# A change to a kernel

A Trainium2 kernel in raw Bass. Each change is traced through the code before it is run; then its result is given, and at the end why.

## The inputs

From the reference program:

~~~python
kernel_name = 'mk_seq_preln_d1_jaxref_r8_d3a063'
~~~

The reference program's inputs, by name, type and shape:

~~~text
L0_attn_hidden_states: float32 [16, 256, 128]
L0_attn_attn_norm_w: float32 [128]
L0_attn_Wq: float32 [128, 64]
L0_attn_Wk: float32 [128, 64]
L0_attn_Wv: float32 [128, 128]
L0_attn_Wg: float32 [128, 128]
L0_attn_Wgk1: float32 [128, 16]
L0_attn_Wgk2: float32 [16, 64]
L0_attn_bgk2: float32 [64]
L0_attn_gnorm_w: float32 [32]
L0_attn_Wo: float32 [128, 128]
L0_attn_mlp_norm_w: float32 [128]
L0_attn_W_gate: float32 [128, 352]
L0_attn_W_up: float32 [128, 352]
L0_attn_W_down: float32 [352, 128]
L0_ffn_ew: float32 [6, 3]
L0_ffn_act_w: float32 [6]
L0_ffn_We: float32 [20, 128, 128]
L0_ffn_be: float32 [20, 128]
L0_ffn_Wq: float32 [6, 128, 128]
L0_ffn_Wk: float32 [6, 128, 128]
L0_ffn_Wv: float32 [6, 128, 128]
L0_ffn_Wo: float32 [6, 128, 128]
L0_ffn_ln_g: float32 [128]
L0_ffn_ln_b: float32 [128]
~~~

## The kernel

This version passes the check below. Parts that the changes do not touch are left out, as marked.

~~~python
from contextlib import ExitStack
import numpy as np
import concourse.bass as bass
from concourse import mybir
ALU = mybir.AluOpType
ACT = mybir.ActivationFunctionType
AX_X = mybir.AxisListType.X
F32 = mybir.dt.float32
F32R = mybir.dt.float32r
U32 = mybir.dt.uint32
P = 128
D = 128
BATCH, T = 16, 256
TILES = BATCH * T // P
LN_EPS, RMS_EPS, FFN_LN_EPS = 1e-5, 1e-6, 1e-6
GH, DK, DV, CHUNK = 4, 16, 32, 64
QK = GH * DK
GATE_NORM = 16.0
RANK = 16
MLP = 352
MT = 3
MROWS = [128, 128, MLP - 256]
TPI = 4
TOK = TPI * P
ITERS = TILES // TPI
BPI = TOK // T
NODES, MAX_PREV, EDGES = 6, 5, 20
H, DH = 8, 16
PAIRS = H // 2
KT = T // P
LIVE = 4
STEPS = NODES * LIVE
GROUPS = BATCH // LIVE
GCOL = 4
VW = 32
PARTS = 3
ROWS = PARTS * 32
UNITS = PAIRS * KT
AT = dict(pv1=2, qk=8, rawT=11, v=14, ctxT=14, proj=17, pv0=23, a_raw=5, a_qk=11, a_v=23, a_ctxT=14, a_node=23, d_ctx=11, f0=23, a_f=5)
S_LEAD, MAX_LEAD, EXP_LEAD = 3, 2, 1
EARLY = 2
PROBS = 2
PE_SWAP = 0
SBANK = (0, 1, 7)
ACT_UNITS = (1, 3, 6)
STACK_DMAS = PARTS * 3
def graph():
    out, at = [], 0
    for c in range(NODES):
        n = min(c + 1, MAX_PREV)
        s = c - n
        out.append(dict(e=(at + n - 1, at, at + n // 2), src=(c - 1, s, s + n // 2)))
        at += n
    return out
GRAPH = graph()
LOGS = "natural_log_exp_and_others"
GATE_BANK, UP_BANK = (6, 7, 6), (6, 7, 7)
class Event:
    def __init__(self, sem, place, events):
        self.sem, self.place, self.events = sem, place, events
    def at(self, n):
        return n * self.events + self.place
C_ID, C_CUM, C_MASK, C_MEAN, C_HEAD, C_STATE, C_END = 0, 128, 256, 768, 896, 900, 1028
def constants():
    c = np.zeros((P, C_END), np.float32)
    i = np.arange(P)
    c[:, C_ID:C_ID + P] = np.eye(P)
    causal = (i[:, None] <= i[None, :]) & (i[:, None] // CHUNK == i[None, :] // CHUNK)
    c[:, C_CUM:C_CUM + P] = causal
    c[:, C_MASK:C_MASK + GH * P] = np.tile(causal, (1, GH))
    c[:, C_MEAN:C_MEAN + P] = (i[:, None] // DV == i[None, :] // DV) / DV
    r = np.arange(QK)
    c[:QK, C_HEAD:C_HEAD + GH] = r[:, None] // DK == np.arange(GH)[None, :]
    c[:QK, C_STATE:C_STATE + P] = r[:, None] // DK == i[None, :] // DV
    return c
def build(nc, a, consts, out):
    ds = bass.ds
    with ExitStack() as ctx:
        def sb(name, shape, dt=F32):
            return ctx.enter_context(nc.sbuf_tensor(name, shape, dt))
        def sem(name):
            return ctx.enter_context(nc.semaphore(name))
        bank = [ctx.enter_context(nc.psum_tensor(f"bank{n}", [P, 512], F32)) for n in range(8)]
        def quads(n):
            return bank[n][:, :].rearrange("p (t d) -> p t d", t=4)
        cst = sb("cst", [P, C_END])
        ident = cst[:, C_ID:C_ID + P]
        cum = cst[:, C_CUM:C_CUM + P]
        causal = cst[:, C_MASK:C_MASK + GH * P].bitcast(U32)
        mean_dv = cst[:, C_MEAN:C_MEAN + P]
        head_mask = cst[0:QK, C_HEAD:C_HEAD + GH]
        state_mask = cst[0:QK, C_STATE:C_STATE + P]
        xall = sb("xall", [P, TILES, D])
        xT = sb("xT", [P, TILES * P])
        wa = sb("wa", [P, 2 * QK + 2 * D])
        wz = sb("wz", [P, QK])
        wo = sb("wo", [P, D])
        wgu = sb("wgu", [P, 2, MLP])
        wd = sb("wd", [P, MT, D])
        bgk = sb("bgk", [P, QK])
        eps_col = sb("eps_col", [P, 1])
        one_col = sb("one_col", [P, 1])
        cols = sb("cols", [P, 3])
        w_res = sb("w_res", [P, NODES, D])
        w_fold = sb("w_fold", [P, NODES, 3, D])
        w_out = sb("w_out", [P, NODES, D])
        bcol = sb("bcol", [P, NODES, 3])
        nb5 = sb("nb5", [P, D])
        lng = sb("lng", [P, 2, D])
        scal = sb("scal", [P, NODES * 4])
        kz = [sb(f"kz{b}", [ROWS, H, T], F32R) for b in range(LIVE)]
        qs = [sb(f"qs{b}", [ROWS, PAIRS, T], F32R) for b in range(LIVE)]
        hl = [sb(f"hl{n}", [P, 2, 2 * T], F32R) for n in range(2)]
        x0T = sb("x0T", [P, LIVE, T])
        qk = [sb(f"qk{n}", [P, 2 * T])[:, :] for n in range(2)]
        parts = nc.dram_tensor("parts", (LIVE, P, 2, 2 * T), F32, kind="Internal").ap()
        UW = 16908
        region = sb("region", [P, UW])
        def carver():
            at = [0]
            def carve(*dims, rows=P):
                n = int(np.prod(dims))
                v = region[0:rows, at[0]:at[0] + n]
                at[0] += n
                assert at[0] <= UW, at[0]
                if len(dims) == 2:
                    v = v.rearrange("p (a b) -> p a b", a=dims[0])
                elif len(dims) == 3:
                    v = v.rearrange("p (a b c) -> p a b c", a=dims[0], b=dims[1])
                return v
            return carve, at
        carve, _ = carver()
        xn = carve(TPI, D)
        xs = carve(TPI)
        hh = carve(TPI, D)
        hT = carve(TOK)
        zb = carve(TPI, QK)
        za = carve(TPI, QK)
        gl = carve(TPI, QK)
        ebq = carve(TOK, rows=QK)
        ebk = carve(TOK, rows=QK)
        qe = carve(TOK, rows=QK)
        ke = carve(TOK, rows=QK)
        qbd = carve(GH, TOK, rows=QK)
        vsb = carve(TPI, D)
        sg = carve(TOK)
        keT = carve(TPI, QK)
        am = carve(TPI, GH * P)
        kvs = carve(BPI, 3, D, rows=QK)
        osb = carve(TOK)
        sq = carve(TOK)
        uu = carve(TOK)
        x2 = carve(TPI, D)
        nn = carve(TPI, D)
        x1n = carve(TPI, D)
        nT = carve(TOK)
        eg = carve(2, TOK)
        hid = carve(MT, TOK)
        st = carve(TPI, 6)
        mv = carve(2, TPI)
# ... lines 161 to 174 left out
        carve, at = carver()
        at[0] = 0
# ... lines 177 to 183 left out
        wgk1 = carve(RANK)
        wgk1T = carve(P, rows=RANK)
        wgk2 = carve(QK, rows=RANK)
        nb5w = carve(D)
        carve, _ = carver()
# ... lines 189 to 199 left out
        fmv = carve(KT)
        fsm = carve(3, KT)
        fve = carve(KT)
        fr = carve(KT)
        frt = carve(3, KT)
        def names(text):
            return {n: sem(n) for n in text.split()}
        def chain(name, events):
            one, events = sem(name), events.split()
            return {e: Event(one, k + 1, len(events)) for k, e in enumerate(events)}
        L = names("x_in const_in wa_in gk_in wo_in mlp_in cols_in nodew_in scal_in ln_in")
        S = names("wz_ok wa_ok wfirst_ok we_t we_c fold_ps fold_ok be_t be_c "
                  "bias_w w_out_ok am0 eps_ok one_ok zero_ok prep_a prep_d")
        A = names("xn_ok h_ok hT_ps hT_ok z_ps b_ps eb_ok q_ps k_ps qe_ok ke_ok qbd_ok "
                  "v_ps v_ok g_ps eg_ok sg_ok keT_ps keT_ok kv_ps am_ok "
                  "n_ok nT_ps nT_ok gate_ps up_ps eg2_ok si_ok hid_ok y_ps res_ok x1_ok xn2_ok "
                  "xT_ps xT_ok t1_ok xa_ok")
        B = names("qk_ps v_ps2 qk_ok hi_ok lo_ok vals_ok s_ps max_ok exp_ok pT_ps pT_act pT_dve pv_ok "
                  "node_ok vones fy_free out_stored")
        A.update(chain("ln1", "bn1 sm1 sd1 mv1 ve_ok rl ra rb rc rstd1_ok"))
        A.update(chain("rms2", "ve2_ok r2l r2a r2b r2c rstd2_ok"))
        A.update(chain("ln2", "bn2 sm2 sd2 mv2 ve3_ok r3l r3a r3b r3c rstd3_ok"))
        B.update(chain("fin", "fin_read fbn fsm fsd fve_ok frl fra frb frc frd fr_ok fc_ok fyn_ok fg_ok fb_ok"))
        A.update(chain("logsig", "zb_ok za_ok e_ok l_ok gl_ok"))
        A.update(chain("state", "kvs_ok s2_ok s3_ok"))
        A.update(chain("outs", "o_ps o_ok"))
# ... lines 226 to 235 left out
        def col(v):
            return v.rearrange("(d a) -> d a", a=1)
        def slots(eng, body):
            for n in range(-1, 3):
                body(*(m if m >= 0 else None for m in (n + 1, n, n - 1, n - 2)))
            with eng.Fori(3, ITERS - 1) as n:
                body(n + 1, n, n - 1, n - 2)
            for n in range(ITERS - 1, ITERS + 2):
                body(*(m if m < ITERS else None for m in (n + 1, n, n - 1, n - 2)))
        LAST = STEPS * GROUPS
        def node_slots(eng, body, tail=4):
            def run(base, m):
                def step(off):
                    k = m - off
                    if isinstance(base, int):
                        n = base * STEPS + k
                        if n < 0 or n >= LAST:
                            return None
                        return Step(n // STEPS, n % STEPS)
                    return Step(base + k // STEPS, k % STEPS)
                body(step)
# ... lines 257 to 264 left out
            def __init__(self, it, m):
                self.it, self.m, self.c, self.b = it, m, m // LIVE, m % LIVE
                self.n2 = m % 2
            def count(self, per=1, plus=0):
                return self.it * (STEPS * per) + (self.m * per + plus)
            def number(self):
                return self.count()
            def early(self):
                return isinstance(self.it, int) and self.it == 0 and self.m < EARLY
            def nodes(self):
                return self.it * ((NODES - 1) * LIVE) + min(self.m + 1, (NODES - 1) * LIVE)
            def finals(self):
                return self.it * LIVE + max(0, self.m + 1 - (NODES - 1) * LIVE)
            def back(self, k):
                if self.m >= k:
                    return Step(self.it, self.m - k)
                if isinstance(self.it, int) and self.it == 0:
                    return None
                return Step(self.it - 1, self.m - k + STEPS)
            def stacks(self):
                return self.it * (16 * STACK_DMAS * NODES) + 16 * STACK_DMAS * (self.c + 1)
        def early_steps(f, i, k, j):
            if i is None and k is not None and isinstance(k, int) and k == ITERS - 1:
                return [Step(0, m) for m in range(EARLY)]
            return []
        def ahead(step, u):
            return step(2 - u // UNITS), u % UNITS
        def score_bank(s, u):
            return bank[SBANK[(s.m * UNITS + u) % len(SBANK)]]
        def copy_unit(eng, x, u):
            pr, qt = u // KT, u % KT
            eng.wait_ge(B["pT_ps"], x.count(UNITS, u + 1))
            last = x.back(1)
            if last is not None and u in (0, 1, UNITS // 2, UNITS // 2 + 1):
                eng.wait_ge(B["pv_ok"], last.count(2, 2 * u // UNITS + 1))
            to = probT[:, 2 * pr:2 * pr + 2, :].rearrange("p h (k q) -> p h k q", k=KT)[:, :, :, qt * P:(qt + 1) * P]
            src = bank[2 + u % 2][:, :].rearrange("p (h k q) -> p h k q", h=2, k=KT)
            if u in ACT_UNITS:
                eng.activation(to, src, ACT.Copy).then_inc(B["pT_act"], 1)
            else:
                eng.tensor_copy(to, src).then_inc(B["pT_dve"], 1)
        def copies(s, upto, eng):
            mine = [u for u in range(UNITS) if (u in ACT_UNITS) == (eng == "act")]
            return s.count(len(mine), sum(u < upto for u in mine))
        def update(bb, c):
            at = (bb * 2 + c // 2) * D
            return bank[[3, 1][c % 2]][0:QK, at:at + D]
        block = ctx.enter_context(nc.Block())
        @block.sync
        def _(sp):
            sp.dma_start(cst[:, :], consts).then_inc(L["const_in"], 16)
            sp.dma_start(wo_raw, a["L0_ffn_Wo"].rearrange("c d n -> d c n")).then_inc(L["nodew_in"], 16)
            sp.dma_start(be_rows, a["L0_ffn_be"]).then_inc(L["nodew_in"], 16)
            sp.dma_start(cols[:, 0:1], col(a["L0_attn_attn_norm_w"])).then_inc(L["cols_in"], 16)
            sp.dma_start(cols[:, 1:2], col(a["L0_attn_mlp_norm_w"])).then_inc(L["cols_in"], 16)
            for h in range(GH):
                sp.dma_start(cols[DV * h:DV * h + DV, 2:3], col(a["L0_attn_gnorm_w"])).then_inc(L["cols_in"], 16)
            sp.dma_start(wa[:, 0:QK], a["L0_attn_Wq"]).then_inc(L["wa_in"], 16)
            sp.dma_start(wa[:, QK:2 * QK], a["L0_attn_Wk"]).then_inc(L["wa_in"], 16)
            sp.dma_start(wa[:, 2 * QK:2 * QK + D], a["L0_attn_Wv"]).then_inc(L["wa_in"], 16)
            sp.dma_start(wa[:, 2 * QK + D:], a["L0_attn_Wg"]).then_inc(L["wa_in"], 16)
            sp.dma_start(wo[:, :], a["L0_attn_Wo"]).then_inc(L["wo_in"], 16)
            sp.dma_start(wgu[:, 0, :], a["L0_attn_W_gate"]).then_inc(L["mlp_in"], 16)
# ... lines 328 to 333 left out
            def phase(step):
# ... lines 335 to 337 left out
                if isinstance(s.it, int) and s.it == 0 and s.m < LIVE:
                    sp.wait_ge(S["zero_ok"], s.b + 1)
                sp.wait_ge(B["lo_ok"], s.count(1, 1))
                sp.dma_start(parts[s.b], hl[s.n2][:, :, :].bitcast(F32)).then_inc(stored[s.n2], 16)
                sp.wait_ge(stored[s.n2], s.it * (16 * STEPS // 2) + 16 * (s.m // 2 + 1))
                for blk in range(PARTS):
                    kp, qp = blk % 2, blk // 2
                    rows = blk * 32
                    for odd in range(2):
                        src = parts[s.b, :, kp, 0:T].rearrange("(j s r) t -> s r j t", j=PAIRS, s=2)[odd]
                        sp.dma_start(kz[s.b][rows + 16 * odd:rows + 16 * odd + 16, odd::2, :].bitcast(F32), src)\
                            .then_inc(stacked[s.b], 16)
                    src = parts[s.b, :, qp, T:2 * T].rearrange("(j r) t -> r j t", j=PAIRS)
                    sp.dma_start(qs[s.b][rows:rows + 32, :, :].bitcast(F32), src).then_inc(stacked[s.b], 16)
            node_slots(sp, phase)
        @block.gpsimd
        def _(pool):
            pool.dma_start(scal[:, 0:18], a["L0_ffn_ew"].rearrange("a b -> (a b)").partition_broadcast(P)).then_inc(L["scal_in"], 16)
            pool.dma_start(scal[:, 18:24], a["L0_ffn_act_w"].partition_broadcast(P)).then_inc(L["scal_in"], 16)
            pool.dma_start(lng[:, 0, :], a["L0_ffn_ln_g"].partition_broadcast(P)).then_inc(L["ln_in"], 16)
            pool.dma_start(lng[:, 1, :], a["L0_ffn_ln_b"].partition_broadcast(P)).then_inc(L["ln_in"], 16)
            for b in range(LIVE):
                pool.memset(kz[b][:, :, :].bitcast(F32), 0.0).then_inc(S["zero_ok"], 1)
            pool.memset(eps_col[:, :], RMS_EPS).then_inc(S["eps_ok"], 1)
            pool.memset(one_col[:, :], 1.0).then_inc(S["one_ok"], 1)
            pool.wait_ge(S["prep_a"], 1)
            pool.wait_ge(S["prep_d"], 1)
            pool.memset(am, 0.0).then_inc(S["am0"], 1)
            def first(f, i, k, j):
                if k is not None:
                    pool.wait_ge(A["sg_ok"], k + 1)
                    pool.wait_ge(A["sq_ok"].sem, A["sq_ok"].at(k))
                    pool.tensor_tensor(osb, osb, sg, ALU.mult).then_inc(A["t1_ok"], 1)
                if i is not None:
                    if k is not None:
                        pool.wait_ge(A["x2_ok"].sem, A["x2_ok"].at(k))
                    pool.wait_ge(A["h_ok"], i + 1)
                    pool.tensor_tensor(xn, hh, xs.unsqueeze(2).to_broadcast([P, TPI, D]), ALU.mult).then_inc(A["xn_ok"], 1)
                if k is not None:
                    pool.wait_ge(A["rstd2_ok"].sem, A["rstd2_ok"].at(k))
                    pool.tensor_tensor(nn, x2, rr2.unsqueeze(2).to_broadcast([P, TPI, D]), ALU.mult).then_inc(A["n_ok"], 1)
                if k is not None:
                    tiles = xall[:, ds(TPI * k, TPI), :]
                    pool.tensor_tensor(tiles, x2, tiles, ALU.add).then_inc(A["res_ok"], 1)
                if f is None and i is not None:
                    pool.wait_ge(A["xT_ok"], -(-LIVE // BPI))
                    for b in range(LIVE):
                        pool.dma_start(x0T[:, b, :], xT[:, T * b:T * b + T]).then_inc(x0_in[b], 16)
                for s in early_steps(f, i, k, j):
                    split(s)
            def split(s):
                pool.wait_ge(B["qk_ok"], s.count(1, 1))
                old = s.back(2)
                if old is not None:
                    pool.wait_ge(stored[s.n2], old.it * (16 * STEPS // 2) + 16 * (old.m // 2 + 1))
                pool.tensor_tensor(hl[s.n2][:, 0, :], qk[s.n2], one_col[:, :].to_broadcast([P, 2 * T]), ALU.mult)\
                    .then_inc(B["hi_ok"], 1)
                pool.wait_ge(B["hi_ok"], s.count(1, 1))
                pool.tensor_tensor(hl[s.n2][:, 1, :], qk[s.n2], hl[s.n2][:, 0, :].bitcast(F32), ALU.subtract)\
                    .then_inc(B["lo_ok"], 1)
            pool.wait_ge(S["one_ok"], 1)
            slots(pool, first)
            pool.wait_ge(A["xT_ok"], ITERS)
# ... lines 401 to 405 left out
            def phase(step):
# ... lines 407 to 409 left out
                if z is not None:
# ... lines 411 to 432 left out
                    pool.wait_ge(B["fr_ok"].sem, B["fr_ok"].at(f))
                    pool.tensor_tensor(fy, fy, fmv.unsqueeze(2).to_broadcast([P, KT, D]), ALU.subtract).then_inc(B["fc_ok"].sem, 1)
                    pool.wait_ge(B["fc_ok"].sem, B["fc_ok"].at(f))
                    pool.tensor_tensor(fy, fy, fr.unsqueeze(2).to_broadcast([P, KT, D]), ALU.mult).then_inc(B["fyn_ok"].sem, 1)
# ... lines 437 to 458 left out
        def _(act):
# ... lines 460 to 465 left out
                              a["L0_ffn_" + w].rearrange("c d n -> d c n")).then_inc(L["nodew_in"], 16)
            act.wait_ge(S["gk1_t"].sem, S["gk1_t"].at(0))
            act.activation(wgk1T, bank[6][0:RANK, 0:P], ACT.Copy).then_inc(S["gk1_c"].sem, 1)
            act.wait_ge(S["be_t"], 1)
            act.activation(beT, bank[7][:, 0:EDGES], ACT.Copy).then_inc(S["be_c"], 1)
            for c in range(NODES):
                act.wait_ge(S["we_t"], c + 1)
                if c >= 2:
                    act.wait_ge(S["fold_ps"], c - 1)
                act.activation(weT[:, c % 2, :], bank[c % 2][:, 0:3 * D], ACT.Copy).then_inc(S["we_c"], 1)
            act.wait_ge(S["prep_d"], 1)
            act.copy(cols[:, 0:1], cols[:, 0:1]).then_inc(S["prep_a"], 1)
            act.preload_act_table_set(LOGS)
            def first(f, i, k, j):
                if i is not None:
                    act.wait_ge(A["qe_ok"], i + 1)
                    for h in range(GH):
                        n = act.activation(qbd[:, h, :], qe, ACT.Copy, scale=head_mask[:, h:h + 1])
                    n.then_inc(A["qbd_ok"], 1)
                    act.wait_ge(A["keT_ps"], i + 1)
                    act.activation(keT, bank[2][:, 0:TPI * QK].rearrange("p (t k) -> p t k", t=TPI), ACT.Copy).then_inc(A["keT_ok"], 1)
                if k is not None:
                    act.wait_ge(A["x2_ok"].sem, A["x2_ok"].at(k))
                    for t in range(TPI):
                        n = act.activation(nn[:, t, :], x2[:, t, :], ACT.Square, accum_out=ss[:, t:t + 1])
                    n.then_inc(A["ss_ok"].sem, 1)
                    inverse_root(ve2, rr2, k, "ve2_ok", "r2l", "r2a")
                if f is not None:
# ... lines 494 to 499 left out
                if i is not None:
                    act.wait_ge(A["g_ps"], i + 1)
                    act.activation(sg, bank[0][:, :], ACT.Tanh, scale=0.5).then_inc(A["eg_ok"], 1)
                if j is not None:
                    gate_tanh(j, 2)
# ... lines 505 to 509 left out
                if f is not None:
                    act.wait_ge(A["hT_ps"], f + 1)
                    act.activation(hT, bank[5][:, :], ACT.Copy).then_inc(A["hT_ok"], 1)
                act.preload_act_table_set(LOGS)
                if f is not None:
                    act.wait_ge(A["za_ok"].sem, A["za_ok"].at(f))
                    act.activation(za, za, ACT.Exp).then_inc(A["e_ok"].sem, 1)
                    act.wait_ge(A["e_ok"].sem, A["e_ok"].at(f))
                    act.activation(za, za, ACT.Ln, bias=1.0).then_inc(A["l_ok"].sem, 1)
                if i is not None:
                    act.wait_ge(A["o_ps"].sem, A["o_ps"].at(i))
                    act.activation(osb, bank[0][:, :], ACT.Copy).then_inc(A["o_ok"].sem, 1)
                    act.wait_ge(A["o_ok"].sem, A["o_ok"].at(i))
                    act.activation(sq, osb, ACT.Square).then_inc(A["sq_ok"].sem, 1)
                if j is not None:
                    inverse_root(ve3, rr3, j, "ve3_ok", "r3l", "r3a")
                if i is not None:
                    act.wait_ge(S["eps_ok"], 1)
                    act.wait_ge(A["ms_ps"].sem, A["ms_ps"].at(i))
                    act.activation(sq, bank[5][:, :], ACT.Ln, bias=eps_col[:, 0:1]).then_inc(A["msl_ok"].sem, 1)
                    act.wait_ge(A["msl_ok"].sem, A["msl_ok"].at(i))
                    act.activation(sq, sq, ACT.Exp, scale=-0.5).then_inc(A["rstd_ok"].sem, 1)
                if f is not None:
                    act.wait_ge(A["b_ps"], f + 1)
                    act.activation(ebq, bank[1][0:QK, :], ACT.Exp, scale=1.0 / GATE_NORM)
                    act.activation(ebk, bank[1][0:QK, :], ACT.Exp, scale=-1.0 / GATE_NORM).then_inc(A["eb_ok"], 1)
                    act.wait_ge(A["v_ps"], f + 1)
                    act.activation(vsb, quads(4), ACT.Copy).then_inc(A["v_ok"], 1)
                if j is not None:
                    act.wait_ge(A["xT_ps"], j + 1)
                    act.activation(xT[:, ds(j * TOK, TOK)], bank[7][:, :], ACT.Copy).then_inc(A["xT_ok"], 1)
            def inverse_root(v, r, n, ready, log, done, sems=A, scale=1.0):
                act.wait_ge(sems[ready].sem, sems[ready].at(n))
                act.activation(r, v, ACT.Ln, scale=scale).then_inc(sems[log].sem, 1)
                act.wait_ge(sems[log].sem, sems[log].at(n))
                act.activation(r, r, ACT.Exp, scale=-0.5).then_inc(sems[done].sem, 1)
            def copy_qk(s, src):
                act.wait_ge(B["qk_ps"], s.count(1, 1))
                old = s.back(2)
                if old is not None:
                    act.wait_ge(B["lo_ok"], old.count(1, 1))
                act.activation(qk[s.n2][:, 0:T], src[:, 0:T], ACT.Identity, bias=bcol[:, s.c, 1:2])
                act.activation(qk[s.n2][:, T:2 * T], src[:, T:2 * T], ACT.Identity, bias=bcol[:, s.c, 0:1]).then_inc(B["qk_ok"], 1)
            def gate_tanh(j, m):
                act.wait_ge(A["gate_ps"], j * MT + m + 1)
                if m == 2:
                    act.wait_ge(A["hid_ok"], j * MT + m - 1)
                act.activation(eg[0:MROWS[m], m % 2, :], bank[GATE_BANK[m]][0:MROWS[m], :], ACT.Tanh, scale=0.5).then_inc(A["eg2_ok"], 1)
            slots(act, first)
            act.preload_act_table_set(LOGS)
# ... lines 560 to 593 left out
            def exps(s, u):
                if s is None:
                    return
                act.wait_ge(B["max_ok"], s.count(UNITS, u + 1))
                back = s.count(UNITS, u - PROBS + 1)
                if not (isinstance(back, int) and back < 1):
                    act.wait_ge(B["pT_ps"], back)
                for k in range(2):
                    i = act.activation(prob[u % PROBS][:, k, :], score_bank(s, u)[:, k * T:(k + 1) * T], ACT.Exp, bias=mx[s.n2][:, u, k:k + 1])
                i.then_inc(B["exp_ok"], 1)
            node_slots(act, phase)
        @block.vector
        def _(dve):
            def scale_q(c):
                return scal[:, 3 * c:3 * c + 1]
# ... lines 609 to 621 left out
            for c in range(NODES):
                dve.tensor_scalar(w_res[:, c, :], we_raw[:, GRAPH[c]["e"][0], :], scale_q(c), None, ALU.mult)
                k = dve.tensor_scalar(w_out[:, c, :], wo_raw[:, c, :], scal[:, 18 + c:19 + c], None, ALU.mult)
            k.then_inc(S["w_out_ok"], 1)
            for c in range(NODES):
                dve.wait_ge(S["fold_ps"], c + 1)
# ... lines 628 to 640 left out
            for c in range(NODES):
                e = GRAPH[c]["e"][0]
                k = dve.tensor_tensor(bprod[:, c, 3:4], beT[:, e:e + 1], scale_q(c), ALU.mult)
            k.then_inc(S["bias_w"], 1)
            dve.wait_ge(S["bo_ps"].sem, S["bo_ps"].at(0))
            dve.tensor_tensor(bcol[:, :, 2:3], bank[5][:, 0:NODES].unsqueeze(2), scal[:, 18:24].unsqueeze(2), ALU.mult)\
                .then_inc(S["bo_ok"].sem, 1)
            dve.wait_ge(S["bo_ok"].sem, S["bo_ok"].at(0))
            dve.wait_ge(S["bias_w"], 1)
            dve.tensor_tensor(bcol[:, :, 2:3], bcol[:, :, 2:3], bprod[:, :, 3:4], ALU.add).then_inc(S["bias_f"].sem, 1)
            dve.wait_ge(S["bias_f"].sem, S["bias_f"].at(0))
            dve.tensor_copy(nb5w, bcol[:, NODES - 1, 2:3].to_broadcast([P, D])).then_inc(S["nb_b"].sem, 1)
            dve.wait_ge(S["nb_ps"].sem, S["nb_ps"].at(0))
            dve.tensor_copy(nb5[:, :], bank[6][:, 256:256 + D]).then_inc(S["prep_d"], 1)
            dve.wait_ge(S["prep_a"], 1)
            def first(f, i, k, j):
                if k is not None:
                    dve.wait_ge(A["t1_ok"], k + 1)
                    dve.wait_ge(A["rstd_ok"].sem, A["rstd_ok"].at(k))
                    dve.tensor_tensor(uu, osb, sq, ALU.mult).then_inc(A["u_ok"].sem, 1)
                if i is not None:
                    dve.wait_ge(A["eb_ok"], i + 1)
                    dve.wait_ge(A["q_ps"], i + 1)
                    dve.tensor_tensor(qe, bank[2][0:QK, :], ebq, ALU.mult).then_inc(A["qe_ok"], 1)
                    dve.wait_ge(A["k_ps"], i + 1)
                    dve.tensor_tensor(ke, bank[3][0:QK, :], ebk, ALU.mult).then_inc(A["ke_ok"], 1)
                if k is not None:
                    dve.wait_ge(A["at_ps"].sem, A["at_ps"].at(k))
                    dve.wait_ge(A["xn_ok"], k + 1)
                    if j is not None:
                        dve.wait_ge(A["res_ok"], j + 1)
                    dve.tensor_tensor(x2, quads(5), xn, ALU.add).then_inc(A["x2_ok"].sem, 1)
                if f is not None:
                    dve.wait_ge(L["x_in"], 32)
                    for t in range(TPI):
                        n = dve.bn_stats(st[:, t, :], xall[:, ds(TPI * f + t, 1), :])
                    n.then_inc(A["bn1"].sem, 1)
                    moments(st, mv, sm, f, "bn1", "sm1", "sd1", "mv1")
# ... lines 679 to 685 left out
                if f is not None:
                    newton(dve, ve, rr, rt, f, "ra", "rb", "rc", "rstd1_ok")
                    dve.wait_ge(A["rstd1_ok"].sem, A["rstd1_ok"].at(f))
                    if i is not None:
                        dve.wait_ge(A["xn_ok"], i + 1)
                    dve.tensor_tensor(xs, rr[:, 0, :], ve[:, 1, :], ALU.mult).then_inc(A["xa_ok"], 1)
                    dve.wait_ge(A["xa_ok"], f + 1)
                    dve.tensor_tensor(xs, xs, rr[:, 1, :], ALU.mult)
                    for t in range(TPI):
                        n = dve.tensor_scalar(hh[:, t, :], xall[:, ds(TPI * f + t, 1), :].squeeze(1), mv[:, 0, t:t + 1], rr[:, 1, t:t + 1],
                                              ALU.subtract, ALU.mult)
                    n.then_inc(A["h_ok"], 1)
                if j is not None:
                    silu_gate(j, 0)
# ... lines 700 to 737 left out
                if f is not None:
                    dve.wait_ge(A["z_ps"], f + 1)
                    zps = bank[1][:, 0:TPI * QK].rearrange("p (t k) -> p t k", t=TPI)
                    dve.tensor_tensor(zb, zps, bgk[:, :].unsqueeze(1).to_broadcast([P, TPI, QK]), ALU.add).then_inc(A["zb_ok"].sem, 1)
                    dve.wait_ge(A["zb_ok"].sem, A["zb_ok"].at(f))
                    dve.scalar_tensor_tensor(za, zb, -1.0, zb, ALU.mult, ALU.min).then_inc(A["za_ok"].sem, 1)
                if j is not None:
                    moments(st2, mv2, sm2, j, "bn2", "sm2", "sd2", "mv2")
                    dve.wait_ge(A["mv2"].sem, A["mv2"].at(j))
                    dve.tensor_scalar(ve3, mv2[:, 1, :], LN_EPS, None, ALU.add).then_inc(A["ve3_ok"].sem, 1)
                if f is not None:
                    dve.wait_ge(A["l_ok"].sem, A["l_ok"].at(f))
                    dve.scalar_tensor_tensor(gl, zb, 0.0, za, ALU.min, ALU.subtract).then_inc(A["gl_ok"].sem, 1)
                if j is not None:
                    newton(dve, ve3, rr3, rt3, j, "r3a", "r3b", "r3c", "rstd3_ok")
                    dve.wait_ge(A["rstd3_ok"].sem, A["rstd3_ok"].at(j))
                    for t in range(TPI):
                        n = dve.tensor_scalar(x1n[:, t, :], xall[:, ds(TPI * j + t, 1), :].squeeze(1), mv2[:, 0, t:t + 1], rr3[:, t:t + 1],
                                              ALU.subtract, ALU.mult)
                    n.then_inc(A["xn2_ok"], 1)
            def moments(stats, mv, t, n, got, first, second, done, A=A):
                dve.wait_ge(A[got].sem, A[got].at(n))
                dve.tensor_tensor(t[:, 0, :], stats[:, :, 1], stats[:, :, 4], ALU.add)
                dve.tensor_tensor(t[:, 1, :], stats[:, :, 1], stats[:, :, 4], ALU.subtract)
                dve.tensor_tensor(t[:, 2, :], stats[:, :, 2], stats[:, :, 5], ALU.add).then_inc(A[first].sem, 1)
                dve.wait_ge(A[first].sem, A[first].at(n))
                dve.tensor_scalar(mv[:, 0, :], t[:, 0, :], 0.5, None, ALU.mult)
                dve.scalar_tensor_tensor(t[:, 1, :], t[:, 1, :], 0.25, t[:, 1, :], ALU.mult, ALU.mult).then_inc(A[second].sem, 1)
                dve.wait_ge(A[second].sem, A[second].at(n))
                dve.scalar_tensor_tensor(mv[:, 1, :], t[:, 2, :], 1.0 / D, t[:, 1, :], ALU.mult, ALU.add).then_inc(A[done].sem, 1)
            def newton(eng, v, r, t, n, first, second, third, done, A=A):
                eng.wait_ge(A[first].sem, A[first].at(n))
                eng.tensor_tensor(t, r, r, ALU.mult).then_inc(A[second].sem, 1)
                eng.wait_ge(A[second].sem, A[second].at(n))
                eng.scalar_tensor_tensor(t, t, -0.5, v, ALU.mult, ALU.mult).then_inc(A[third].sem, 1)
                eng.wait_ge(A[third].sem, A[third].at(n))
                eng.scalar_tensor_tensor(r, t, 1.5, r, ALU.add, ALU.mult).then_inc(A[done].sem, 1)
            def ends(bb, c):
                at = bb * T + (c + 1) * CHUNK - 1
                return ebq[:, at:at + 1]
            def silu_gate(j, m):
                n = MROWS[m]
                dve.wait_ge(A["eg2_ok"], j * MT + m + 1)
                dve.scalar_tensor_tensor(eg[0:n, m % 2, :], eg[0:n, m % 2, :], 1.0, bank[GATE_BANK[m]][0:n, :], ALU.add, ALU.mult)\
                    .then_inc(A["si_ok"], 1)
            def times_up(j, m):
                n = MROWS[m]
                dve.wait_ge(A["up_ps"], j * MT + m + 1)
                dve.wait_ge(A["si_ok"], j * MT + m + 1)
                dve.tensor_tensor(hid[0:n, m, :], bank[UP_BANK[m]][0:n, :], eg[0:n, m % 2, :], ALU.mult).then_inc(A["hid_ok"], 1)
            def scores(i, t):
                dve.wait_ge(S["am0"], 1)
                dve.wait_ge(a_ps[t], i + 1)
                dve.copy_predicated(am[:, t, :], causal, bank[[4, 2][t % 2]][:, :]).then_inc(A["am_ok"], 1)
# ... lines 792 to 823 left out
            def maxes(s, u):
                if s is None:
                    return
                dve.wait_ge(B["s_ps"], s.count(UNITS, u + 1))
                dve.tensor_reduce(mx[s.n2][:, u, :], score_bank(s, u)[:, :].rearrange("p (h k) -> p h k", h=2), AX_X, ALU.max,
                                  negate=True).then_inc(B["max_ok"], 1)
            node_slots(dve, phase)
        @block.tensor
        def _(pe):
            def mm(o, w, x, start=True, stop=True, skip=False):
                return pe.matmul(o, w, x, start=start, stop=stop, skip_group_check=skip)
            pe.wait_ge(L["const_in"], 16)
            pe.wait_ge(L["gk_in"], 48)
            pe.transpose(bank[6][0:RANK, 0:P], wgk1, ident).then_inc(S["gk1_t"].sem, 1)
            pe.wait_ge(S["gk1_c"].sem, S["gk1_c"].at(0))
            mm(bank[6][:, 128:128 + QK], wgk1T, wgk2).then_inc(S["gk_ps"].sem, 1)
            pe.wait_ge(L["nodew_in"], 16 * 6)
            pe.transpose(bank[7][:, 0:EDGES], be_rows, ident[0:EDGES, 0:EDGES]).then_inc(S["be_t"], 1)
            w3 = wqkv_raw.rearrange("p j (c n) -> p j c n", c=NODES)
            for c in range(NODES + 1):
# ... lines 844 to 858 left out
            for c in range(NODES):
                for j in range(3):
                    e = GRAPH[c]["e"][j]
                    k = mm(bank[4][:, 3 * c + j:3 * c + j + 1], w3[:, j, c, :], beT[:, e:e + 1])
            k.then_inc(S["bias_ps"].sem, 1)
            pe.wait_ge(S["bias_c"].sem, S["bias_c"].at(0))
            for c in range(NODES):
                k = mm(bank[5][:, c:c + 1], wo_raw[:, c, :], bprod[:, c, 2:3])
            k.then_inc(S["bo_ps"].sem, 1)
            pe.wait_ge(S["nb_b"].sem, S["nb_b"].at(0))
            pe.wait_ge(S["wa_ok"], 1)
            mm(bank[6][:, 256:256 + D], nb5w, ident).then_inc(S["nb_ps"].sem, 1)
            pe.wait_ge(S["prep_d"], 1)
            def first(f, i, k, j):
                if j is not None:
                    pe.wait_ge(A["nT_ok"], j + 1)
                    gate(j, 0)
                if k is not None:
                    pe.wait_ge(A["u_ok"].sem, A["u_ok"].at(k))
                    for t in range(TPI):
                        n = mm(bank[5][:, t * P:(t + 1) * P], uu[:, t * P:(t + 1) * P], wo[:, :])
                    n.then_inc(A["at_ps"].sem, 1)
                for s in early_steps(f, i, k, j):
                    project_qk(s, bank[2 + s.m])
                if i is not None:
                    pe.wait_ge(A["ke_ok"], i + 1)
                    mm(bank[0][:, :], wa[:, 2 * QK + D:], hT).then_inc(A["g_ps"], 1)
                    for t in range(TPI):
                        n = pe.transpose(bank[2][:, t * QK:(t + 1) * QK], ke[:, t * P:(t + 1) * P], ident[0:QK, 0:QK])
                    n.then_inc(A["keT_ps"], 1)
                if j is not None:
                    if not (isinstance(j, int) and j == 0):
                        pe.wait_ge(A["xT_ok"], j)
                    gate(j, 1)
                if i is not None:
                    pe.wait_ge(L["const_in"], 16)
                    pe.wait_ge(A["keT_ok"], i + 1)
                    pe.wait_ge(A["v_ok"], i + 1)
                    for odd in range(2):
                        r = CHUNK * odd
                        for bb in range(BPI):
                            for c in range(odd, 3, 2):
                                t = bb * KT + c // 2
                                n = mm(update(bb, c), keT[r:r + CHUNK, t, :], vsb[r:r + CHUNK, t, :])
                        n.then_inc(A["kv_ps"], 1)
                    pe.wait_ge(A["qbd_ok"], i + 1)
                    for t in range(2):
                        heads_scores(i, t)
                if k is not None:
                    pe.wait_ge(A["n_ok"], k + 1)
                    for t in range(TPI):
                        n = pe.transpose(bank[5][:, t * P:(t + 1) * P], nn[:, t, :], ident)
                    n.then_inc(A["nT_ps"], 1)
                if j is not None:
# ... lines 913 to 923 left out
                if f is not None:
                    pe.wait_ge(A["h_ok"], f + 1)
                    if k is not None:
                        pe.wait_ge(A["nT_ok"], k + 1)
                    for t in range(TPI):
                        n = pe.transpose(bank[5][:, t * P:(t + 1) * P], hh[:, t, :], ident)
                    n.then_inc(A["hT_ps"], 1)
                if j is not None:
                    pe.wait_ge(A["si_ok"], j * MT + MT)
                    for m in range(MT):
                        if m == MT - 1:
                            pe.wait_ge(A["hid_ok"], j * MT + MT)
                        for t in range(TPI):
                            n = mm(bank[6][:, t * P:(t + 1) * P], hid[0:MROWS[m], m, t * P:(t + 1) * P], wd[0:MROWS[m], m, :],
                                   start=(m == 0 and t == 0), stop=(m == MT - 1), skip=True)
                    n.then_inc(A["y_ps"], 1)
                if f is not None:
                    pe.wait_ge(A["hT_ok"], f + 1)
                    if i is not None:
                        pe.wait_ge(A["kvs_ok"].sem, A["kvs_ok"].at(i))
                    for t in range(TPI):
                        n = mm(bank[1][:, t * QK:(t + 1) * QK], hT[:, t * P:(t + 1) * P], wz[:, :])
                    n.then_inc(A["z_ps"], 1)
                if i is not None:
                    pe.wait_ge(A["sg_ok"], i + 1)
                    pe.wait_ge(A["s3_ok"].sem, A["s3_ok"].at(i))
                    for t in range(TPI):
                        pe.wait_ge(A["am_ok"], TPI * i + t + 1)
                        for h in range(GH):
                            mm(bank[0][DV * h:DV * h + DV, t * P:(t + 1) * P], vsb[:, t, DV * h:DV * h + DV],
                               am[:, t, h * P:(h + 1) * P], stop=False, skip=True)
                        for cc in range(2):
                            c = 2 * (t % KT) + cc
                            if c > 0:
                                at = t * P + cc * CHUNK
                                n = mm(bank[0][:, at:at + CHUNK], kvs[:, t // KT, c - 1, :], qe[:, at:at + CHUNK],
                                       start=False, skip=True)
                    n.then_inc(A["o_ps"].sem, 1)
                if f is not None:
                    mm(bank[2][0:QK, :], wa[:, 0:QK], hT).then_inc(A["q_ps"], 1)
                    mm(bank[3][0:QK, :], wa[:, QK:2 * QK], hT).then_inc(A["k_ps"], 1)
                if i is not None:
                    pe.wait_ge(A["sq_ok"].sem, A["sq_ok"].at(i))
                    mm(bank[5][:, :], mean_dv, sq).then_inc(A["ms_ps"].sem, 1)
                if f is not None:
                    pe.wait_ge(A["gl_ok"].sem, A["gl_ok"].at(f))
                    for t in range(TPI):
                        n = mm(bank[1][0:QK, t * P:(t + 1) * P], gl[:, t, :], cum)
                    n.then_inc(A["b_ps"], 1)
                    for t in range(TPI):
                        n = mm(bank[4][:, t * P:(t + 1) * P], hT[:, t * P:(t + 1) * P], wa[:, 2 * QK:2 * QK + D])
                    n.then_inc(A["v_ps"], 1)
                if j is not None:
                    pe.wait_ge(A["xn2_ok"], j + 1)
                    for t in range(TPI):
                        n = pe.transpose(bank[7][:, t * P:(t + 1) * P], x1n[:, t, :], ident)
                    n.then_inc(A["xT_ps"], 1)
            def source(s, n):
                return x0T[:, s.b, :] if n < 0 else node[:, s.b, n, :]
            def project_qk(s, to):
                g = GRAPH[s.c]["src"]
                pe.wait_ge(x0_in[s.b], 16 * s.it + 16)
                if s.c > 0:
                    pe.wait_ge(B["node_ok"], s.back(LIVE).nodes())
                mm(to[:, 0:T], w_fold[:, s.c, 1, :], source(s, g[1]))
                mm(to[:, T:2 * T], w_fold[:, s.c, 0, :], source(s, g[0])).then_inc(B["qk_ps"], 1)
            def heads_scores(i, t):
                mm(bank[[4, 2][t % 2]][:, :].rearrange("p (h c) -> p h c", h=GH), ke[:, t * P:(t + 1) * P],
                   qbd[:, :, t * P:(t + 1) * P]).then_inc(a_ps[t], 1)
            def gate(j, m):
                mm(bank[GATE_BANK[m]][0:MROWS[m], :], wgu[:, 0, m * P:m * P + MROWS[m]], nT).then_inc(A["gate_ps"], 1)
            def up(j, m):
                mm(bank[UP_BANK[m]][0:MROWS[m], :], wgu[:, 1, m * P:m * P + MROWS[m]], nT).then_inc(A["up_ps"], 1)
            slots(pe, first)
            pe.wait_ge(A["xT_ok"], ITERS)
# ... lines 999 to 1072 left out
            def scores(s, u):
                if s is None:
                    return
                pr, qt = u // KT, u % KT
                if u == 0:
                    pe.wait_ge(stacked[s.b], s.stacks())
                back = s.count(UNITS, u - len(SBANK) + 1)
                if not (isinstance(back, int) and back < 1):
                    pe.wait_ge(B["exp_ok"], back)
                mm(score_bank(s, u)[:, :].rearrange("p (h k) -> p h k", h=2), qs[s.b][:, pr, qt * P:(qt + 1) * P],
                   kz[s.b][:, 2 * pr:2 * pr + 2, :]).then_inc(B["s_ps"], 1)
            def project(d):
                to, prev, ctx_n = bank[4 + d.n2], source(d, GRAPH[d.c]["src"][0]), ctxT[d.n2]
                pe.wait_ge(B["ctxT_ok"].sem, B["ctxT_ok"].at(d.number()))
                if d.c < NODES - 1:
                    mm(to[:, T:2 * T], w_res[:, d.c, :], prev, stop=False)
                    mm(to[:, T:2 * T], w_out[:, d.c, :], ctx_n, start=False).then_inc(B["node_ps"].sem, 1)
                else:
                    for t in range(KT):
                        r, o = slice(t * P, (t + 1) * P), slice(T + t * P, T + (t + 1) * P)
                        mm(to[:, o], prev[:, r], w_res[:, d.c, :], stop=False)
                        k = mm(to[:, o], ctx_n[:, r], w_out[:, d.c, :], start=False)
                    k.then_inc(B["node_ps"].sem, 1)
            node_slots(pe, phase)
_INS = ['L0_attn_hidden_states', 'L0_attn_attn_norm_w', 'L0_attn_Wq', 'L0_attn_Wk', 'L0_attn_Wv', 'L0_attn_Wg', 'L0_attn_Wgk1',
# ... lines 1098 to 1100 left out
def kernel(**inputs):
# ... lines 1102 to 1105 left out
    for name in _INS:
        v = np.ascontiguousarray(inputs[name])
        arrays[f"in_{name}"] = v
        aps[name] = nc.dram_tensor(f"in_{name}", v.shape, mybir.dt.from_np(v.dtype), kind="ExternalInput").ap()
    arrays["in_constants"] = constants()
    consts = nc.dram_tensor("in_constants", (P, C_END), F32, kind="ExternalInput").ap()
    out = nc.dram_tensor("out_0", (BATCH, T, D), F32, kind="ExternalOutput").ap()
# ... lines 1113 to 1116 left out
~~~

## The check

Each version is built for the chip and then run in the instruction-level simulator with its race detector on. The run must end, and the outputs must be finite and agree with the reference within bounds. A version can fail by a data race, a semaphore race, a deadlock, NaN or inf, wrong values, a read of memory that it has not written, or a refusal by the build. The simulator fills memory that was never written with NaN and refuses most reads of bytes that still belong to an earlier tile. The race detector takes semaphore waits and drains, with what follows from them, as order. Queue order serves between TensorE's matmuls and transposes, except in the row-tile case below; on another engine it does not order a compute instruction's write after an earlier compute instruction's read, whatever the distance. It also counts as data races, when nothing orders them, two engines on one PSUM bank and 32-partition quadrant, reads included; two matmuls from different row tiles of one tiling mode into one bank and quadrant; and two Pool instructions in which different Q7 cores both read or both write the same 16 partitions, the cores being counted from each operand's start partition. A wait on an engine's compute instruction covers its earlier compute instructions. Most reads of SBUF or PSUM bytes last written under another tensor's name are refused, padding included.

## Change 1, to the kernel above

~~~diff
--- before.py
+++ after.py
@@ -60,7 +60,7 @@
         self.sem, self.place, self.events = sem, place, events
     def at(self, n):
         return n * self.events + self.place
-C_ID, C_CUM, C_MASK, C_MEAN, C_HEAD, C_STATE, C_END = 0, 128, 256, 768, 896, 900, 1028
+C_ID, C_CUM, C_MASK, C_MEAN, C_HEAD, C_STATE, C_SIGN, C_END = 0, 128, 256, 768, 896, 900, 1028, 1029
 def constants():
     c = np.zeros((P, C_END), np.float32)
     i = np.arange(P)
@@ -72,6 +72,7 @@
     r = np.arange(QK)
     c[:QK, C_HEAD:C_HEAD + GH] = r[:, None] // DK == np.arange(GH)[None, :]
     c[:QK, C_STATE:C_STATE + P] = r[:, None] // DK == i[None, :] // DV
+    c[:, C_SIGN] = np.where(i < QK, 1.0, -1.0) / GATE_NORM
     return c
 def build(nc, a, consts, out):
     ds = bass.ds
@@ -89,6 +90,7 @@
         causal = cst[:, C_MASK:C_MASK + GH * P].bitcast(U32)
         mean_dv = cst[:, C_MEAN:C_MEAN + P]
         head_mask = cst[0:QK, C_HEAD:C_HEAD + GH]
+        sign_col = cst[:, C_SIGN:C_SIGN + 1]
         state_mask = cst[0:QK, C_STATE:C_STATE + P]
         xall = sb("xall", [P, TILES, D])
         xT = sb("xT", [P, TILES * P])
@@ -114,7 +116,7 @@
         x0T = sb("x0T", [P, LIVE, T])
         qk = [sb(f"qk{n}", [P, 2 * T])[:, :] for n in range(2)]
         parts = nc.dram_tensor("parts", (LIVE, P, 2, 2 * T), F32, kind="Internal").ap()
-        UW = 16908
+        UW = 17000
         region = sb("region", [P, UW])
         def carver():
             at = [0]
@@ -136,12 +138,11 @@
         hT = carve(TOK)
         zb = carve(TPI, QK)
         za = carve(TPI, QK)
-        gl = carve(TPI, QK)
-        ebq = carve(TOK, rows=QK)
-        ebk = carve(TOK, rows=QK)
-        qe = carve(TOK, rows=QK)
-        ke = carve(TOK, rows=QK)
-        qbd = carve(GH, TOK, rows=QK)
+        gl = carve(TPI, 2 * QK)
+        eb = carve(TOK)
+        qke = carve(TOK)
+        qe, ke = qke[0:QK, :], qke[QK:2 * QK, :]
+        qbd = carve(GH, TOK)[QK:2 * QK]
         vsb = carve(TPI, D)
         sg = carve(TOK)
         keT = carve(TPI, QK)
@@ -210,7 +211,7 @@
         L = names("x_in const_in wa_in gk_in wo_in mlp_in cols_in nodew_in scal_in ln_in")
         S = names("wz_ok wa_ok wfirst_ok we_t we_c fold_ps fold_ok be_t be_c "
                   "bias_w w_out_ok am0 eps_ok one_ok zero_ok prep_a prep_d")
-        A = names("xn_ok h_ok hT_ps hT_ok z_ps b_ps eb_ok q_ps k_ps qe_ok ke_ok qbd_ok "
+        A = names("xn_ok h_ok hT_ps hT_ok z_ps b_ps eb_ok qkp_ps qke_ok qbd_ok "
                   "v_ps v_ok g_ps eg_ok sg_ok keT_ps keT_ok kv_ps am_ok "
                   "n_ok nT_ps nT_ok gate_ps up_ps eg2_ok si_ok hid_ok y_ps res_ok x1_ok xn2_ok "
                   "xT_ps xT_ok t1_ok xa_ok")
@@ -478,7 +479,7 @@
             act.preload_act_table_set(LOGS)
             def first(f, i, k, j):
                 if i is not None:
-                    act.wait_ge(A["qe_ok"], i + 1)
+                    act.wait_ge(A["qke_ok"], i + 1)
                     for h in range(GH):
                         n = act.activation(qbd[:, h, :], qe, ACT.Copy, scale=head_mask[:, h:h + 1])
                     n.then_inc(A["qbd_ok"], 1)
@@ -531,8 +532,7 @@
                     act.activation(sq, sq, ACT.Exp, scale=-0.5).then_inc(A["rstd_ok"].sem, 1)
                 if f is not None:
                     act.wait_ge(A["b_ps"], f + 1)
-                    act.activation(ebq, bank[1][0:QK, :], ACT.Exp, scale=1.0 / GATE_NORM)
-                    act.activation(ebk, bank[1][0:QK, :], ACT.Exp, scale=-1.0 / GATE_NORM).then_inc(A["eb_ok"], 1)
+                    act.activation(eb, bank[1][:, :], ACT.Exp, scale=sign_col).then_inc(A["eb_ok"], 1)
                     act.wait_ge(A["v_ps"], f + 1)
                     act.activation(vsb, quads(4), ACT.Copy).then_inc(A["v_ok"], 1)
                 if j is not None:
@@ -660,10 +660,8 @@
                     dve.tensor_tensor(uu, osb, sq, ALU.mult).then_inc(A["u_ok"].sem, 1)
                 if i is not None:
                     dve.wait_ge(A["eb_ok"], i + 1)
-                    dve.wait_ge(A["q_ps"], i + 1)
-                    dve.tensor_tensor(qe, bank[2][0:QK, :], ebq, ALU.mult).then_inc(A["qe_ok"], 1)
-                    dve.wait_ge(A["k_ps"], i + 1)
-                    dve.tensor_tensor(ke, bank[3][0:QK, :], ebk, ALU.mult).then_inc(A["ke_ok"], 1)
+                    dve.wait_ge(A["qkp_ps"], i + 1)
+                    dve.tensor_tensor(qke, bank[2][:, :], eb, ALU.mult).then_inc(A["qke_ok"], 1)
                 if k is not None:
                     dve.wait_ge(A["at_ps"].sem, A["at_ps"].at(k))
                     dve.wait_ge(A["xn_ok"], k + 1)
@@ -747,7 +745,9 @@
                     dve.tensor_scalar(ve3, mv2[:, 1, :], LN_EPS, None, ALU.add).then_inc(A["ve3_ok"].sem, 1)
                 if f is not None:
                     dve.wait_ge(A["l_ok"].sem, A["l_ok"].at(f))
-                    dve.scalar_tensor_tensor(gl, zb, 0.0, za, ALU.min, ALU.subtract).then_inc(A["gl_ok"].sem, 1)
+                    for c in range(2):
+                        n = dve.scalar_tensor_tensor(gl[:, :, c * QK:(c + 1) * QK], zb, 0.0, za, ALU.min, ALU.subtract)
+                    n.then_inc(A["gl_ok"].sem, 1)
                 if j is not None:
                     newton(dve, ve3, rr3, rt3, j, "r3a", "r3b", "r3c", "rstd3_ok")
                     dve.wait_ge(A["rstd3_ok"].sem, A["rstd3_ok"].at(j))
@@ -774,7 +774,7 @@
                 eng.scalar_tensor_tensor(r, t, 1.5, r, ALU.add, ALU.mult).then_inc(A[done].sem, 1)
             def ends(bb, c):
                 at = bb * T + (c + 1) * CHUNK - 1
-                return ebq[:, at:at + 1]
+                return eb[0:QK, at:at + 1]
             def silu_gate(j, m):
                 n = MROWS[m]
                 dve.wait_ge(A["eg2_ok"], j * MT + m + 1)
@@ -881,10 +881,10 @@
                 for s in early_steps(f, i, k, j):
                     project_qk(s, bank[2 + s.m])
                 if i is not None:
-                    pe.wait_ge(A["ke_ok"], i + 1)
+                    pe.wait_ge(A["qke_ok"], i + 1)
                     mm(bank[0][:, :], wa[:, 2 * QK + D:], hT).then_inc(A["g_ps"], 1)
                     for t in range(TPI):
-                        n = pe.transpose(bank[2][:, t * QK:(t + 1) * QK], ke[:, t * P:(t + 1) * P], ident[0:QK, 0:QK])
+                        n = pe.transpose(bank[2][:, t * QK:(t + 1) * QK], ke[:, t * P:(t + 1) * P], ident[QK:2 * QK, QK:2 * QK])
                     n.then_inc(A["keT_ps"], 1)
                 if j is not None:
                     if not (isinstance(j, int) and j == 0):
@@ -960,15 +960,14 @@
                                        start=False, skip=True)
                     n.then_inc(A["o_ps"].sem, 1)
                 if f is not None:
-                    mm(bank[2][0:QK, :], wa[:, 0:QK], hT).then_inc(A["q_ps"], 1)
-                    mm(bank[3][0:QK, :], wa[:, QK:2 * QK], hT).then_inc(A["k_ps"], 1)
+                    mm(bank[2][:, :], wa[:, 0:2 * QK], hT).then_inc(A["qkp_ps"], 1)
                 if i is not None:
                     pe.wait_ge(A["sq_ok"].sem, A["sq_ok"].at(i))
                     mm(bank[5][:, :], mean_dv, sq).then_inc(A["ms_ps"].sem, 1)
                 if f is not None:
                     pe.wait_ge(A["gl_ok"].sem, A["gl_ok"].at(f))
                     for t in range(TPI):
-                        n = mm(bank[1][0:QK, t * P:(t + 1) * P], gl[:, t, :], cum)
+                        n = mm(bank[1][:, t * P:(t + 1) * P], gl[:, t, :], cum)
                     n.then_inc(A["b_ps"], 1)
                     for t in range(TPI):
                         n = mm(bank[4][:, t * P:(t + 1) * P], hT[:, t * P:(t + 1) * P], wa[:, 2 * QK:2 * QK + D])
~~~

### Trace

1. The diff, hunk by hunk.
 - Constants: `C_SIGN` = 1028, `C_END` = 1029, a new column, `sign_col` [128,1].
 - `UW` 16908 → 17000.
 - Carves: `gl` becomes [4,128], one `eb` [512] replaces `ebq`/`ebk`, one `qke` replaces `qe`/`ke`. `ke` now lies on partitions 64..127 and `qbd` is `[QK:2*QK]` of a full carve.
 - Semaphores: `q_ps k_ps qe_ok ke_ok` become `qkp_ps qke_ok`.
 - ACT: the `qbd` wait changes, and one Exp over bank 1 uses `scale=sign_col`.
 - DVE: one `qke` multiply from bank 2, `gl` written twice, `ends` reads `eb[0:QK]`.
 - PE: the `keT` transpose uses ident[64:128, 64:128], one projection goes into bank 2, and the `cum` product fills all 128 rows of bank 1.

2. Constants. `cst`, the DRAM tensor and `constants()` all take `C_END`, so each is [128,1029]. Column 1028 is +1/16 for i < 64 and -1/16 otherwise. `C_STATE` occupies 900..1027, so nothing overlaps. Does ACT read `sign_col` before it lands? ACT waits `b_ps`, PE raises it, and PE opened with `pe.wait_ge(L["const_in"], 16)`. The order reaches the ACT read.

3. Space. `gl` adds 256 columns, `eb` saves 512 and `qke` saves 512, so the first view shrinks by 768. The printed carves formerly summed to 16676 and now sum to 15908, to which lines 161 to 174 add the same as before. The assert against 17000 cannot fire in this view, and the other views keep their sizes under a larger bound. Growth of the tensors is 92 + 1 columns, 372 bytes per partition. The printed `sb` tensors total 46556 words, 186224 bytes, against about 208 KiB (212992 bytes); unseen tensors may add to it, but growth is small.

4. Moved offsets: do setup buffers now overlap live data differently? Every first-phase buffer after `gl` shifts. Pool waits `prep_a` and `prep_d`, DVE waits `prep_a`, ACT waits `prep_d`, and PE waits `prep_d`. `prep_d` follows `nb_ps`, PE's last setup matmul, which covers PE's earlier reads. The setup readers are therefore finished before any new write. At the other end Pool and PE wait `xT_ok` = ITERS = 8 before node work on `region`. Some node lines are left out, but that gate does not depend on offsets. All views carry the name `region`, so no name is foreign.

5. Projection. `wa[:, 0:QK]` holds Wq and `wa[:, QK:2*QK]` holds Wk, so `wa[:, 0:128]` with `hT` gives q on rows 0..63 and k on rows 64..127 of bank 2, N = 512, one bank exactly. Is bank 2 free? In the same slot, before it, PE waits `am_ok` up to TPI*i+4, so DVE's copies out of banks 4 and 2 have ended. `keT_ok` was waited too. In slot -1 only f = 0 exists and setup is over. Slot 0 has i = 0, f = 1 and the waits named. This closes.

6. Gate product. `gl` is written by two DVE ops, columns 0..63 and 64..127 of each t, both from `zb` and `za` in shape [128,4,64]. The increment sits on the second, and a wait covers the earlier one. PE then uses `gl[:, t, :]` [128,128] against `cum` [128,128], output [128,128]. Both halves equal the same cumulative sum b. Bank 1 was read by DVE for `zb`, which precedes `gl_ok`, so the write is ordered. Rewriting `gl` for f+1: DVE waited `eb_ok` for f at the head of that slot, and ACT had waited `b_ps`. That closes the write after read.

7. Exp. `eb` row p < 64 is exp(b/16) and row p ≥ 64 is exp(-b/16), the former two results. The Trainium skill (ScalarE: Activation LUTs) allows a [128,1] pointer scale with a PSUM input. Can ACT overwrite `eb` for f while DVE still reads it for i? DVE reads it in `qke` and through `ends`, in the state work. PE issues `b_ps` after waiting `gl_ok` at f, later on DVE than `qke`; PE also waited `s3_ok` at i before the output matmuls. Hence every read precedes. Next, does PE reuse bank 1 before ACT finishes? `update` for the next i sits behind `qke_ok`, and DVE waited `eb_ok` for it.

8. `qke`. DVE multiplies bank 2 (PSUM) by `eb` (SBUF), both from partition 0 with 128 rows: one PSUM input, legal. Its old contents are read by ACT (`qbd`) and by PE (`ke` transposes, `heads_scores`, `qe` products). PE waits `qbd_ok` and issues all of those before the next `qkp_ps`, which DVE waits. For i = 0 the value is 1, for i = 3 it is 4, for i = 7 it is 8; one increment per f matches each. `qke_ok` is likewise one per i and is waited as i + 1 by ACT and PE.

9. `qbd`. ACT reads `qe` and `head_mask` on 0..63 and writes 64..127. Is a shifted start legal? The two operands hold 64 partitions each, starting at quadrant boundaries, and each names its own start; the Trainium skill does not say that an ACT output must share its input's partitions. `head_mask` rows follow the input rows, so row 64+r gets qe[r] times mask[r]. `heads_scores` pairs `ke` row 64+r = k[r] with it: the same dot product. All 64 rows and all four heads are written before PE reads. The previous reads of `qbd` lie before `qkp_ps`, hence before `qke_ok`.

10. Transpose. `ke` starts at partition 64 and so does ident[64:128, 64:128], an identity. Output [128,64] goes to bank 2 at t*64. DVE's read of bank 2 ended with `qke_ok`.

11. Row tiles. `keT` transposes and `heads_scores` moved from row tile 0 to 64 with K = 64. Does another K = 64 matmul from row 0 reach banks 2 or 4? `kvs` × `qe` goes to bank 0 only, and `qe` and `kvs` both start at 0. `update` uses row 0 for even c into bank 3 and row 64 for odd c into bank 1. The projections, v and g use K = 128. No bank gains two row tiles of one mode among printed lines.

12. Bank 3 lost its k projection and with it a `k_ps` wait. `update` for i+1 rewrites it; PE has waited `s3_ok` at i, after DVE's state reads. `early_steps` at k = 7 uses banks 2 and 3 once i is None; `am_ok` and `s3_ok` for i = 7 were waited one slot earlier. The lines of the state work are left out, and only their `ends` operand is altered, to `eb[0:QK]`, the same rows as `ebq`.

13. Weighing. No step left a fault. The riskiest new access is PE reading `qbd` and `ke` on partitions 64..127, closed by `pe.wait_ge(A["qbd_ok"], i + 1)` and matching start partitions. Residual risk is a builder rule on the partition-shifted ACT write or an unseen line. The forecast is a pass.

Verdict before the run: it passes the check (chance of passing: 88 in 100).

### Result

The version passed the check.

## Why change 1 passed

A near version failed with a data race:

~~~text
RaceCondition: Serialization hazard (Pool instruction with Q7 core 4 writing SBUF partitions 64-79 then Pool instruction with Q7 core 0 writing SBUF partitions 64-79): the earlier instruction is Pool instruction #14 and engine Pool is only synchronized with Pool instructions through #4 when the current instruction issues; two Q7 cores both reading, or both writing, the same 16 SBUF partitions at the same time can corrupt data and hang the Pool engine (seen on trn2 hardware). Make the Pool engine wait for the earlier instruction's completion before it issues the current one.
Earlier instruction:
[cut]
~~~

From that version to this one (the hunks that bear on the fault; 3 others are left out):

~~~diff
--- before.py
+++ after.py
@@ -61,5 +61,5 @@
     def at(self, n):
         return n * self.events + self.place
-C_ID, C_CUM, C_MASK, C_MEAN, C_HEAD, C_STATE, C_END = 0, 128, 256, 768, 896, 900, 1028
+C_ID, C_CUM, C_MASK, C_MEAN, C_HEAD, C_STATE, C_SIGN, C_END = 0, 128, 256, 768, 896, 900, 1028, 1029
 def constants():
     c = np.zeros((P, C_END), np.float32)
@@ -73,4 +73,5 @@
     c[:QK, C_HEAD:C_HEAD + GH] = r[:, None] // DK == np.arange(GH)[None, :]
     c[:QK, C_STATE:C_STATE + P] = r[:, None] // DK == i[None, :] // DV
+    c[:, C_SIGN] = np.where(i < QK, 1.0, -1.0) / GATE_NORM
     return c
 def build(nc, a, consts, out):
@@ -90,4 +91,5 @@
         mean_dv = cst[:, C_MEAN:C_MEAN + P]
         head_mask = cst[0:QK, C_HEAD:C_HEAD + GH]
+        sign_col = cst[:, C_SIGN:C_SIGN + 1]
         state_mask = cst[0:QK, C_STATE:C_STATE + P]
         xall = sb("xall", [P, TILES, D])
@@ -101,5 +103,4 @@
         eps_col = sb("eps_col", [P, 1])
         one_col = sb("one_col", [P, 1])
-        sign_col = sb("sign_col", [P, 1])
         cols = sb("cols", [P, 3])
         w_res = sb("w_res", [P, NODES, D])
@@ -361,6 +362,4 @@
             pool.memset(eps_col[:, :], RMS_EPS).then_inc(S["eps_ok"], 1)
             pool.memset(one_col[:, :], 1.0).then_inc(S["one_ok"], 1)
-            pool.memset(sign_col[0:QK, :], 1.0 / GATE_NORM)
-            pool.memset(sign_col[QK:2 * QK, :], -1.0 / GATE_NORM).then_inc(S["sign_ok"], 1)
             pool.wait_ge(S["prep_a"], 1)
             pool.wait_ge(S["prep_d"], 1)
~~~

The place most easily broken is the per-partition scale, whose sign flips at partition 64. This version fills it on the host with `c[:, C_SIGN] = np.where(i < QK, 1.0, -1.0) / GATE_NORM` and loads it with the rest of `cst`. ACT's Exp waits for `b_ps`, and PE began with `pe.wait_ge(L["const_in"], 16)`, so the column has landed before the read. The change adds no Pool instruction, and the printed Pool compute operands all start at partition 0.

The near version built the column on Pool. `pool.memset(sign_col[QK:2 * QK, :], -1.0 / GATE_NORM)` starts at 64, so core 0 serves partitions 64-79. The message names an earlier write of those partitions by core 4. That fits an operand starting at 0 and spanning more than 64 partitions, likely the memset of `one_col`. It cannot be `sign_col[0:QK, :]`, which stops at partition 63. No wait stood between them.

The rule, from the message and the check's text, is that two Q7 cores may not both write the same 16 partitions unordered, even in different buffers. Counting from the operand's start is a settled fact. The Trainium skill adds that consecutive Pool instructions are no barrier between cores.

The trace in hindsight. The forecast was right. Step 2 decided it: it follows `sign_col` through `b_ps` to `const_in`.

Step 3 is false in its total: "sum to 46556 words, 186224 bytes". The printed `sb` tensors sum to 48604 words, 194416 bytes; the gap of 2048 words equals the two `hl` tensors. That leaves about 18,400 bytes under about 212,800, so its conclusion stands.

Step 9 rested on a guess about the ACT write shifted from partitions 0..63 to 64..127. The pass settles that the build and simulator accept it, not what the chip does. Steps 4, 7 and 12 leaned on left-out setup or state lines. No step looked at Q7 cores, which this version gives no new work.

To carry over. When a constant needs different values on different partition ranges, check any Pool instruction that starts above partition 0 against earlier unwaited Pool writes to the same partitions in any buffer. A column loaded with the host constants needs only its load ordered before the read.
